# A change to a kernel

A Trainium2 kernel in raw Bass for eight cores. Each change is traced through the code before it is run; then its result is given, and at the end why.

## The inputs

From the reference program:

~~~python
kernel_name = 'mk_seq_postln_d1_jaxref_1024_450b25'
~~~

The reference program's inputs, by name, type and shape, before any split over the cores:

~~~text
L0_attn_input_tensor: float32 [8, 4096, 1024]
L0_attn_ln_gamma: float32 [1024]
L0_attn_ln_beta: float32 [1024]
L0_attn_W_in: float32 [1024, 4232]
L0_attn_b_in: float32 [4232]
L0_attn_A_log: float32 [8]
L0_attn_D_skip: float32 [8]
L0_attn_dt_bias: float32 [8]
L0_attn_W_out: float32 [2048, 1024]
L0_attn_b_out: float32 [1024]
L0_ffn_U1: float32 [1024, 256]
L0_ffn_V1: float32 [256, 4096]
L0_ffn_b1: float32 [4096]
L0_ffn_U2: float32 [4096, 256]
L0_ffn_V2: float32 [256, 1024]
L0_ffn_b2: float32 [1024]
~~~

## The kernel

This version passes the check below. Parts that the changes do not touch are left out, as marked.

~~~python
import numpy as np
from contextlib import ExitStack
import concourse.bass as bass
import concourse.mybir as mybir
from concourse.bass import AP
from concourse.bass_utils import run_bass_kernel_spmd
F32 = mybir.dt.float32
I32 = mybir.dt.int32
AF = mybir.ActivationFunctionType
ALU = mybir.AluOpType
D = 1024
SEQ = 4096
HEADS = 8
T = 512
NT = SEQ // T
NC = 4
EPS = 1e-5
RING = 6
WZ, WX, WO, WU2, WU1, WV1, WV2, WP = 0, 16, 32, 48, 56, 58, 66, 68
TZ, TX, TO = WZ, WX, WO
TP = 48
PAIR = {1: 4, 2: 5, 3: 3, 4: 0, 5: 1, 6: 6, 7: 2}
RAW = {1: 0, 2: 2, 6: 3}
COMB = {4: 0, 5: 1, 7: 2, 3: 3}
def build_nc():
    nc = bass.Bass("TRN2", target_bir_lowering=False)
    ctx = ExitStack()
    def din(name, shape):
        return nc.dram_tensor(name, shape, F32, kind="ExternalInput")
    dx = din("x", [SEQ, D])
    dxf = din("xf", [8, 128, SEQ])
    dw = din("wst", [84, 128, 1024])
# ... lines 33 to 50 left out
    dout = nc.dram_tensor("out", [SEQ, D], F32, kind="ExternalOutput")
    dscr = nc.dram_tensor("scr", [2, 8, T], F32, kind="Internal")
    dwt = nc.dram_tensor("wt", [64, 128, 1024], F32, kind="Internal")
    def sb(name, *shape):
        return ctx.enter_context(nc.sbuf_tensor(name, list(shape), F32))
    uT = [sb("uT0", 128, 8, T), sb("uT1", 128, 8, T)]
# ... lines 57 to 59 left out
    xs = [sb("xs0", 128, NC, 512), sb("xs1", 128, NC, 512)]
    M = [sb("M0", 128, 2, 2, 384), sb("M1", 128, 2, 2, 384)]
    W = sb("W", 128, 2, 384)
    abc = sb("abc", 128, 2, T)
    S = sb("S", 128, 4608)
    MV = [sb("MV0", 128, T), sb("MV1", 128, T)]
# ... lines 66 to 71 left out
    PT = sb("PT", 128, 2, T)
    Hs = sb("Hs", 128, 4, T)
    bxb = sb("bxb", 128, 2048)
    bob = sb("bob", 128, 1024)
    b2b = sb("b2b", 128, 1024)
# ... lines 77 to 102 left out
    wT = dtl
    su = [S[:, i * 1024:(i + 1) * 1024].rearrange("p (a b) -> p a b", a=4) for i in range(3)]
    sy = [S[:, 3072 + i * 512:3072 + (i + 1) * 512].rearrange("p (a b) -> p a b", a=2) for i in range(3)]
    hp = [S[:, 3072 + i * 768:3072 + (i + 1) * 768].rearrange("p (a b) -> p a b", a=3) for i in range(2)]
    tw = [S[:, i * 2048:(i + 1) * 2048].rearrange("p (a b) -> p a b", a=4) for i in range(2)]
    tw += [uT[1][:, i * 4:(i + 1) * 4, :] for i in range(2)]
    Wf = xst[1]
    Rb, Mb = xst[0][:, 0:512], xst[0][:, 512:1024]
    QT = PT
    PS = ctx.enter_context(nc.psum_tensor("PS", [128, 4096], F32))
    def ps(bank, n=512, off=0, p0=0, pn=128):
        return PS[p0:p0 + pn, bank * 512 + off:bank * 512 + off + n]
    def sem(name):
        return ctx.enter_context(nc.semaphore(name))
    pe_lnb, pe_dt, pe_bc, pe_z, pe_atm, pe_btm, pe_g = (
        sem(n) for n in ("pe_lnb", "pe_dt", "pe_bc", "pe_z", "pe_atm", "pe_btm", "pe_g"))
    pe_t, pe_p, pe_h, pe_q, pe_f, pe_xs, pe_y, pe_hinc, pe_o = (
        sem(n) for n in ("pe_t", "pe_p", "pe_h", "pe_q", "pe_f", "pe_xs", "pe_y", "pe_hinc", "pe_o"))
    pe_zp, pe_xp, pe_op = (sem(n) for n in ("pe_zp", "pe_xp", "pe_op"))
    v_u = sem("v_u")
    v_pro, v_st, v_dg, v_na, v_bc, v_a, v_stk, v_gb = (
        sem(n) for n in ("v_pro", "v_st", "v_dg", "v_na", "v_bc", "v_a", "v_stk", "v_gb"))
    v_x1T, v_e, v_mv, v_m, v_qt, v_xs, v_f, v_out, v_g, v_h, v_o, v_x1 = (
        sem(n) for n in ("v_x1T", "v_e", "v_mv", "v_m", "v_qt", "v_xs", "v_f", "v_out", "v_g", "v_h",
                         "v_o", "v_x1"))
    v_zc, v_xp, v_op, v_s3, v_sy, v_su, v_hp = (
        sem(n) for n in ("v_zc", "v_xp", "v_op", "v_s3", "v_sy", "v_su", "v_hp"))
    s_pro, s_l, s_w, s_z, s_e, s_mv, s_p, s_gelu, s_rm, s_uT, s_zc = (
        sem(n) for n in ("s_pro", "s_l", "s_w", "s_z", "s_e", "s_mv", "s_p", "s_gelu", "s_rm", "s_uT", "s_zc"))
    g_bw, g_b2, g_tw = (sem(n) for n in ("g_bw", "g_b2", "g_tw"))
    d_res, d_out, d_scr, d_r, d_xf, d_abc = (
        sem(n) for n in ("d_res", "d_out", "d_scr", "d_r", "d_xf", "d_abc"))
    d_xst = [sem("d_xst%d" % i) for i in range(2)]
    d_tl, d_ts = ([sem("%s%d" % (n, i)) for i in range(4)] for n in ("d_tl", "d_ts"))
    d_w = [sem("d_w%d" % i) for i in range(RING)]
    d_late, d_xf0 = sem("d_late"), sem("d_xf0")
    d_row = [sem("d_row%d" % i) for i in range(NC)]
    n_res, n_late = 12, 6
    d_ts_all = [16 * (6 + 4)] * 4
    def zbase(j, q):
        return 28 * (j - 1) + 7 * q
    def xbase(j, g):
        return 14 * (j - 1) + 7 * g
    def z_weights(j, q, ns):
        return [((dw, WZ + 4 * q + RAW[n]) if n in RAW else (dwt, TZ + 4 * q + COMB[n]), pe_zp, zbase(j, q) + n)
                for n in ns]
    def o_weights(j, q, ns):
        return [((dw, WO + 4 * q + RAW[n]) if n in RAW else (dwt, TO + 4 * q + COMB[n]), pe_op, zbase(j, q) + n)
                for n in ns]
    def x_weights(j, g, ns):
        out = []
        for n in ns:
            for h in range(2):
                if n in RAW:
                    place = (dw, WX + 8 * g + 4 * h + RAW[n])
                else:
                    place = (dwt, TX + 8 * g + 4 * h + COMB[n])
                out.append((place, pe_xp, xbase(j, g) + n))
        return out
    first, rest = (1, 2, 3, 4), (5, 6, 7)
    stream = []
    for q in range(4):
        stream += [((dw, WZ + 4 * q + 2 * kh + fh), pe_z, 4 * q + 2 * fh + 2) for fh in range(2) for kh in range(2)]
        stream += [((dw, WX + 8 * (q // 2) + 4 * h + 2 * kh + q % 2), pe_xs, 4 * q + 4)
               for kh in range(2) for h in range(2)]
        if q:
            stream += [((dw, WO + 4 * (q - 1) + i), pe_o, 4 * q) for i in range(4)]
    stream += [((dw, WO + 12 + i), pe_o, 16) for i in range(4)]
    n_first = len(stream)
    for j in range(1, NT + 1):
        if j < NT:
            stream += z_weights(j, 0, first + rest)
        stream += [((dw, WU1 + i), pe_p, 2 * j) for i in range(2)]
        for p in range(16):
            if p % 2 == 0:
                stream += [((dw, WV1 + p // 2), pe_h, 32 * (j - 1) + 2 * p + 4)]
            if p:
                stream += [((None, p - 1), pe_q, 16 * (j - 1) + p)]
        stream += [((None, 15), pe_q, 16 * j)]
        if j < NT:
            stream += x_weights(j, 0, (1,))
        stream += [((dw, WV2 + i), pe_f, 4 * j) for i in range(2)]
        if j < NT:
            stream += x_weights(j, 0, first[1:] + rest) + z_weights(j, 1, first + rest)
            stream += o_weights(j, 0, first + rest) + z_weights(j, 2, first + rest)
            stream += x_weights(j, 1, first + rest) + o_weights(j, 1, first + rest)
            stream += z_weights(j, 3, first + rest)
            stream += o_weights(j, 2, first + rest) + o_weights(j, 3, first + rest)
    landings, landed = [0] * RING, []
    for n, ((tensor, _), _, _) in enumerate(stream):
        landings[n % RING] += 16 if tensor else 32
        landed.append(landings[n % RING])
    def sync_program(e):
# ... lines 196 to 199 left out
        ):
            e.dma_start(out=dst, in_=src).then_inc(d_res, 16)
        for n, ((tensor, place), _, _) in enumerate(stream):
            if n == n_first:
                for i in range(4):
                    e.wait_ge(d_ts[i], d_ts_all[i])
            if n == RING:
                for dst, src in (
                    (mask[:], dmask.ap()), (Dbc[:], AP(ddsk, 0, [[0, 128], [1, 8]])),
                    (bxb[:], AP(dbx, 0, [[0, 128], [1, 2048]])), (bob[:], AP(dbo, 0, [[0, 128], [1, 1024]])),
                    (b2b[:], AP(db2, 0, [[0, 128], [1, 1024]])), (b1[:], db1.ap()),
                ):
                    e.dma_start(out=dst, in_=src).then_inc(d_late, 16)
            if n >= RING:
                _, done, count = stream[n - RING]
                e.wait_ge(done, count)
            if tensor is None:
                e.dma_start(out=ring[:, n % RING, 0:512],
                            in_=AP(dwt, (TP + place) * 131072, [[1024, 128], [1, 512]])).then_inc(d_w[n % RING], 16)
                e.dma_start(out=ring[:, n % RING, 512:896],
                            in_=AP(dw, (WP + place) * 131072, [[1024, 128], [1, 384]])).then_inc(d_w[n % RING], 16)
                continue
            e.dma_start(out=ring[:, n % RING], in_=AP(tensor, place * 131072, [[1024, 128], [1, 1024]])).then_inc(
                d_w[n % RING], 16)
        e.wait_ge(d_out, 16 * NC * NT)
    def tensor_program(e):
        taken = 0
        def slot():
            nonlocal taken
            n = taken
            taken += 1
            e.wait_ge(d_w[n % RING], landed[n])
            return ring[:, n % RING]
        def ln_broadcast(j):
            e.wait_ge(v_dg, j + 1)
            if j == 1:
                e.wait_ge(v_h, 3)
            elif j:
                e.wait_ge(v_f, 4 * (j - 1))
            e.matmul(ps(6), ones[:, 0:128], Wf[:, 0:512], start=True, stop=True)
            e.matmul(ps(7), ones[:, 0:128], Wf[:, 512:1024], start=True, stop=True).then_inc(pe_lnb, 1)
        def dt_and_bc(j):
            if j == 0:
                for k in range(8):
                    e.wait_ge(s_uT, k + 1)
                    dt = e.matmul(ps(6, p0=32 * (k % 4), pn=8), wdt[:, k, :], uT[0][:, k, :], start=(k < 4), stop=(k >= 4))
                    bc = e.matmul(ps(7), wbc[:, k, :], uT[0][:, k, :], start=(k == 0), stop=(k == 7))
                dt.then_inc(pe_dt, 1)
                bc.then_inc(pe_bc, 1)
                return
            e.wait_ge(s_uT, 8 * j + 8)
            e.wait_ge(v_h, 8 * j)
            for k in range(8):
                mm = e.matmul(ps(6, p0=32 * (k % 4), pn=8), wdt[:, k, :], uT[j % 2][:, k, :], start=(k < 4), stop=(k >= 4))
            mm.then_inc(pe_dt, 1)
            for k in range(8):
                mm = e.matmul(ps(7), wbc[:, k, :], uT[j % 2][:, k, :], start=(k == 0), stop=(k == 7))
            mm.then_inc(pe_bc, 1)
        def z_group(q):
            for i in range(4):
                n = 4 * q + i
                if i % 2 == 0:
                    w = [slot(), slot()]
                if i >= 2 or q == 1:
                    e.wait_ge(s_z, n - 1)
                elif q >= 2:
                    e.wait_ge(v_o, 4 * (q - 2) + 3)
                for k in range(8):
                    o = (k % 4) * 256 + (i % 2) * 128
                    mm = e.matmul(ps(i % 2), w[k // 4][:, o:o + 128], uT[0][:, k, :], start=(k == 0), stop=(k == 7))
                mm.then_inc(pe_z, 1)
        def operand(n, a, combined, k, half):
            if n in (1, 2):
                return a[:, k + half * (n - 1), 0:256]
            if n in (5, 7):
                return a[:, k + (half if n == 7 else 0), 256:512]
            return combined[{4: 0, 3: 1, 6: 2}[n]][:, k, :]
        def z_product(j, q, n):
            a, x = ((0, 2) if q == 3 else (2, 0))
            bank = a if n in (1, 3, 5, 7) else x
            sc, vc = 16 * (j - 1) + 4 * q, 12 * (j - 1) + 3 * q
            if n == 3 and q == 0:
                e.wait_ge(v_su, j)
            if n == 5 and q == 0:
                e.wait_ge(v_s3, j)
            if n >= 3:
                done, count = {3: (s_zc, sc + 1), 4: (v_zc, vc + 1), 5: (s_zc, sc + 2),
                               6: (s_zc, sc + 3), 7: (v_zc, vc + 2)}[n]
                e.wait_ge(done, count)
            elif q == 0 and j == 1:
                e.wait_ge(v_o, 16)
            elif q == 0:
                e.wait_ge(v_op, zbase(j, 0) - 2 + n)
            elif q == 1:
                e.wait_ge(v_xp, xbase(j, 0) + 5 + n)
            else:
                e.wait_ge(v_op, zbase(j, q - 2) + 5 + n)
            w = slot()
            for i in range(2):
                for k in range(4):
                    mm = e.matmul(ps(bank, 256, i * 256), w[:, k * 256 + i * 128:k * 256 + (i + 1) * 128],
                                  operand(n, uT[j % 2], su, k, 4), start=(n in (1, 2, 4) and i == 0 and k == 0),
                                  stop=(k == 3), skip_group_check=True)
            mm.then_inc(pe_zp, 1)
        def x_product(j, g, n):
            bank = 0 if n in (1, 3, 5, 7) else 2
            if n >= 3:
                e.wait_ge(v_xp, xbase(j, g) + n - 2)
            elif g and n == 1:
                e.wait_ge(v_zc, 12 * (j - 1) + 9)
            elif g:
                e.wait_ge(s_zc, 16 * (j - 1) + 12)
            w = [slot(), slot()]
            for i in range(2):
                for k in range(4):
                    mm = e.matmul(ps(bank + i), operand(n, uT[j % 2], su, k, 4)[:, i * 128:(i + 1) * 128],
                                  w[k // 2][:, (k % 2) * 512:(k % 2 + 1) * 512], start=(n in (1, 2, 4) and k == 0),
                                  stop=(k == 3), skip_group_check=True)
            mm.then_inc(pe_xp, 1)
        def o_product(j, q, n):
            a, x = ((0, 2) if q in (0, 3) else (2, 0))
# ... lines 321 to 338 left out
            for i in range(2):
                for k in range(2):
                    mm = e.matmul(ps(bank + i), operand(n, sz[q % 2], sy, k, 2)[:, i * 128:(i + 1) * 128],
                                  w[:, k * 512:(k + 1) * 512], start=(n in (1, 2, 4) and k == 0),
                                  stop=(k == 1), skip_group_check=True)
            mm.then_inc(pe_op, 1)
        def chain(j):
            e.wait_ge(v_bc, j + 1)
# ... lines 347 to 361 left out
        def ffn(j):
            x1T = uT[j % 2]
            e.wait_ge(v_x1, 4 * j + 4)
            for f in range(8):
                if f >= 4:
                    e.wait_ge(v_x1T, 8 * j + f - 3)
                elif f in (0, 2) and j + 1 < NT:
                    done, count = (v_zc, 12 * j + 3) if f == 0 else (s_zc, 16 * j + 4)
                    e.wait_ge(done, count)
                for c in range(NC):
                    mm = e.transpose(ps(f % 4, 128, c * 128), r[:, c, f * 128:(f + 1) * 128], ident[:])
                mm.then_inc(pe_t, 1)
            w = [slot(), slot()]
            if j + 1 < NT:
                e.wait_ge(v_gb, j + 2)
            for mt in range(2):
# ... lines 378 to 384 left out
            def hidden(m):
                if m % 4 == 0:
                    w1[m // 4] = slot()
                if m >= 4:
                    e.wait_ge(s_gelu, 32 * j + m - 3)
                for k in range(2):
                    o = (m % 4) * 256 + k * 128
                    mm = e.matmul(ps(m % 4), w1[m // 4][:, o:o + 128], PT[:, k, :], start=(k == 0), stop=(k == 1))
                mm.then_inc(pe_h, 1)
            def second(p):
                w = slot()
                e.wait_ge(v_hp, 16 * j + p + 1)
                for n in (1, 2, 7, 3, 4, 5, 6):
                    o = PAIR[n] * 128
                    mm = e.matmul(ps(4 + (n - 1) // 2, 256, (n - 1) % 2 * 256), w[:, o:o + 128],
                                  operand(n, Hs[:, 2 * (p % 2):2 * (p % 2) + 2], hp[p % 2], 0, 1)
                                  if n in (1, 2, 5, 7) else hp[p % 2][:, {4: 0, 3: 1, 6: 2}[n], :],
                                  start=(p == 0 and n in (1, 3, 5, 7)), stop=(p == 15), skip_group_check=True)
                mm.then_inc(pe_q, 1)
            hidden(0)
            hidden(1)
            for p in range(1, 16):
                hidden(2 * p)
                hidden(2 * p + 1)
                second(p - 1)
            second(15)
        def ffn_out(j):
            w = [slot(), slot()]
            e.wait_ge(v_qt, j + 1)
            for c in range(NC):
                if c >= 2:
                    e.wait_ge(v_f, 4 * j + c - 1)
                for n2 in range(2):
                    for k2 in range(2):
                        mm = e.matmul(ps(4 + 2 * (c % 2) + n2), QT[:, k2, c * 128:(c + 1) * 128],
                                      w[k2][:, n2 * 512:(n2 + 1) * 512], start=(k2 == 0), stop=(k2 == 1))
                mm.then_inc(pe_f, 1)
        def x_group(q):
            w = [slot(), slot(), slot(), slot()]
            for c in range(NC):
                n = 4 * q + c
                if c >= 2 or q == 1:
                    e.wait_ge(v_xs, n - 1)
                elif q >= 2:
                    e.wait_ge(v_o, 4 * (q - 2) + 4)
                for k in range(8):
                    mm = e.matmul(ps(2 + c % 2), uT[0][:, k, c * 128:(c + 1) * 128],
                                  w[k // 2][:, (k % 2) * 512:(k % 2 + 1) * 512], start=(k == 0), stop=(k == 7))
                mm.then_inc(pe_xs, 1)
        def ssm(j, q, b):
            n = 8 * j + 2 * q + b
            X, m, ts = xs[q % 2], M[q % 2], slice(b * 256, (b + 1) * 256)
            if j:
                e.wait_ge(v_xp, xbase(j, q // 2) + ((2, 7) if q % 2 == 0 else (6, 5))[b])
            else:
                e.wait_ge(v_xs, 4 * q + 2 * b + 2)
            e.wait_ge(v_m, n + 1)
            if n % 8:
                e.wait_ge(v_g, n)
            elif j:
                e.wait_ge(v_f, 4 * j)
            else:
                e.wait_ge(v_gb, 1)
            for hh in range(2):
                for pt in range(2):
                    pc = slice(hh * 256 + pt * 128, hh * 256 + (pt + 1) * 128)
                    e.matmul(ps(4 + hh, 256, pt * 256), X[:, 2 * b, pc], m[:, b, hh, 0:256],
                             start=(pt == 0), stop=False, skip_group_check=True)
                    e.matmul(ps(4 + hh, 128, pt * 256 + 128), X[:, 2 * b + 1, pc], m[:, b, hh, 256:384],
                             start=False, stop=False, skip_group_check=True)
            e.wait_ge(v_mv, 4 * j + q + 1)
            if n:
                e.wait_ge(v_h, n)
            for pt in range(2):
                for hh in range(2):
                    hp = slice(hh * 64, (hh + 1) * 64)
                    mm = e.matmul(ps(4 + hh, 256, pt * 256), hS[hp, q, pt * 128:(pt + 1) * 128], MV[q % 2][hp, ts],
                                  start=False, stop=True, skip_group_check=True)
            mm.then_inc(pe_y, 1)
            e.wait_ge(g_bw, 4 * j + q + 1)
            if j + 1 < NT and (q, b) == ((0, 0) if j else (1, 1)):
                e.wait_ge(s_rm, j + 2)
            for s in range(2):
                for hh in range(2):
                    mm = e.matmul(ps(6, 256, 0, hh * 64, 64), Bw[q % 2][:, 2 * b + s, hh, :],
                                  X[:, 2 * b + s, hh * 256:(hh + 1) * 256], start=(s == 0), stop=(s == 1))
            mm.then_inc(pe_hinc, 1)
        def o_group(q):
            w = [slot(), slot(), slot(), slot()]
            for c in range(NC):
                n = 4 * q + c
                e.wait_ge(v_g, 2 * q + c // 2 + 1)
                if c >= 2 or q == 3:
                    e.wait_ge(v_o, n - 1)
                elif c == 0:
                    e.wait_ge(s_z, 4 * (q + 1) + 4)
                else:
                    e.wait_ge(v_xs, 4 * (q + 1) + 4)
                for n2 in range(2):
                    for kk in range(4):
                        o = (kk % 2) * 512
                        mm = e.matmul(ps(2 * (c % 2) + n2), sz[q % 2][:, kk, c * 128:(c + 1) * 128],
                                      w[kk // 2 * 2 + n2][:, o:o + 512], start=(kk == 0), stop=(kk == 3))
                mm.then_inc(pe_o, 1)
        e.wait_ge(d_res, 16 * n_res)
        ln_broadcast(0)
        dt_and_bc(0)
        z_group(0)
        chain(0)
        x_group(0)
        z_group(1)
        ssm(0, 0, 0)
        x_group(1)
        ssm(0, 0, 1)
        o_group(0)
        z_group(2)
        ssm(0, 1, 0)
        x_group(2)
        ln_broadcast(1)
        ssm(0, 1, 1)
        o_group(1)
        z_group(3)
        ssm(0, 2, 0)
        x_group(3)
        ssm(0, 2, 1)
        ssm(0, 3, 0)
        o_group(2)
        ssm(0, 3, 1)
        o_group(3)
        for j in range(1, NT):
            dt_and_bc(j)
            for n in first + rest:
                z_product(j, 0, n)
            chain(j)
            ffn(j - 1)
            x_product(j, 0, 1)
            ffn_out(j - 1)
            x_product(j, 0, 2)
            x_product(j, 0, 3)
            if j + 1 < NT:
                ln_broadcast(j + 1)
            for n in first[3:] + rest:
                x_product(j, 0, n)
# ... lines 528 to 557 left out
            for n in first + rest:
                o_product(j, 3, n)
        ffn(NT - 1)
        ffn_out(NT - 1)
    def vector_program(e):
        e.memset(hS[:], 0.0)
# ... lines 564 to 578 left out
        def ln_rows(c, done):
            e.drain()
            for i in range(2):
                for h in range(2):
                    e.bn_stats(bst[:, c + i, h, :], r[:, c + i, h * 512:(h + 1) * 512])
            e.drain()
            for i in range(2):
                e.bn_aggr(mv[:, c + i, :], bst[:, c + i, :, :].rearrange("p a b -> p (a b)"))
            rsqrt(slice(c, c + 2))
            for i in range(c, c + 2):
                e.tensor_scalar(r[:, i, :], r[:, i, :], mv[:, i, 0:1], rs[:, i:i + 1],
                                ALU.subtract, ALU.mult).then_inc(done, 1)
        def row_stats(j, c):
            if j:
                e.wait_ge(d_xst[c % 2], 16 * (2 * (j - 1) + c // 2 + 1))
                rows = xst[c % 2][:]
            else:
                e.wait_ge(d_row[c], 16)
                rows = r[:, c, :]
            for i in range(2):
                st = e.bn_stats(bst[:, c, i, :], rows[:, i * 512:(i + 1) * 512])
            if j:
                st.then_inc(v_st, 1)
        def row_scales(j):
            e.drain()
            for c in range(NC):
                e.bn_aggr(mv[:, c, :], bst[:, c, :, :].rearrange("p a b -> p (a b)"))
            rsqrt(slice(0, NC))
            e.scalar_tensor_tensor(nm[:], mv[:, :, 0], -1.0, rs[:], ALU.mult, ALU.mult)
            e.drain()
        def row_diagonals(j):
            if j == 0:
                e.wait_ge(d_res, 16 * n_res)
            e.drain()
            for c in range(NC):
                e.tensor_scalar_mul(Wf[:, c * 128:(c + 1) * 128], ident[:], rs[:, c:c + 1])
            for c in range(NC):
                dg = e.tensor_scalar_mul(Wf[:, 512 + c * 128:512 + (c + 1) * 128], ident[:], nm[:, c:c + 1])
            dg.then_inc(v_dg, 1)
        def ln1(j):
            for c in range(NC):
                row_stats(j, c)
            row_scales(j)
            row_diagonals(j)
# ... lines 623 to 654 left out
        def columns(j):
# ... lines 656 to 666 left out
            e.drain().then_inc(v_gb, 1)
        def differences(j, q):
            n = 4 * j + q
            m = M[q % 2]
            e.wait_ge(d_abc, 16 * (n + 1))
            if n >= 2:
                e.wait_ge(pe_y, 2 * n - 2)
            for b in range(2):
                for hh in range(2):
                    h, t0 = 2 * q + hh, b * 256
                    e.tensor_scalar(m[:, b, hh, 0:256], abc[:, hh, t0:t0 + 256],
                                    atm[:, 2 * b, 32 + h:33 + h], 0.0, ALU.subtract, ALU.min)
                    dif = e.tensor_scalar(m[:, b, hh, 256:384], abc[:, hh, t0 + 128:t0 + 256],
                                          atm[:, 2 * b + 1, 32 + h:33 + h], 0.0, ALU.subtract, ALU.min)
            dif.then_inc(v_e, 1)
        def masks(j, q, b):
            n = 4 * j + q
            m = M[q % 2]
            e.drain()
            for hh in range(2):
                h = 2 * q + hh
                e.tensor_scalar_mul(W[:, hh, 0:256], Gm[:, b, 0:256], atm[:, 2 * b, h:h + 1])
                e.tensor_scalar_mul(W[:, hh, 256:384], Gm[:, b, 256:384], atm[:, 2 * b + 1, h:h + 1])
            e.drain()
            if b == 0:
                e.wait_ge(s_e, n + 1)
            e.tensor_tensor(m[:, b], m[:, b], W[:], ALU.mult)
            e.drain()
            for hh in range(2):
                h = 2 * q + hh
                for o in (0, 256):
                    dd = e.scalar_tensor_tensor(m[:, b, hh, o:o + 128], ident[:], Dbc[:, h:h + 1],
                                                m[:, b, hh, o:o + 128], ALU.mult, ALU.add)
            dd.then_inc(v_m, 1)
        def carries(j, q):
            e.wait_ge(s_mv, 4 * j + q + 1)
            e.tensor_copy(el[q % 2][:], MV[q % 2][:, 255:512:256])
            e.drain()
            e.tensor_tensor(MV[q % 2][:], MV[q % 2][:], C2[:], ALU.mult).then_inc(v_mv, 1)
        def all_masks(j, q):
            differences(j, q)
            carries(j, q)
            masks(j, q, 0)
            masks(j, q, 1)
        def xs_out(j, q, c):
            n = 16 * j + 4 * q + c
            e.wait_ge(pe_xs, n + 1)
            if c == 0 and 4 * j + q >= 2:
                e.wait_ge(pe_hinc, 2 * (4 * j + q) - 2)
            e.tensor_tensor(xs[q % 2][:, c, :], ps(2 + c % 2), bxb[:, q * 512:(q + 1) * 512],
                            ALU.add).then_inc(v_xs, 1)
        def gate(j, q, b):
            n = 8 * j + 2 * q + b
            ts = slice(b * 256, (b + 1) * 256)
            e.wait_ge(pe_y, n + 1)
            e.wait_ge(s_z, 16 * j + 4 * q + 4)
            e.tensor_tensor(sz[q % 2][:, :, ts], PS[:, 2048:3072].rearrange("p (a b) -> p a b", a=4),
                            sz[q % 2][:, :, ts], ALU.mult).then_inc(v_g, 1)
            e.wait_ge(pe_hinc, n + 1)
            e.scalar_tensor_tensor(hS[:, q, :], hS[:, q, :], el[q % 2][:, b:b + 1], ps(6, 256),
                                   ALU.mult, ALU.add).then_inc(v_h, 1)
        def z_add(j, q, n):
            z = sz[q % 2]
            e.wait_ge(pe_zp, zbase(j, q) + n)
            e.wait_ge(s_zc, 16 * (j - 1) + 4 * q + {2: 1, 5: 3, 6: 2}[n])
            a, x = ((0, 2) if q == 3 else (2, 0))
            p = ps(a if n == 5 else x).rearrange("p (a b) -> p a b", a=2)
            dst = {2: z[:, 0:2, 0:256], 5: z[:, 2:4, 256:512], 6: z[:, 2:4, 0:256]}[n]
            e.tensor_tensor(dst, p, dst, ALU.add).then_inc(v_zc, 1)
        def x_sum(j, g, n):
            e.wait_ge(pe_xp, xbase(j, g) + n)
            bank = 0 if n in (1, 3, 5, 7) else 2
            p = PS[:, bank * 512:(bank + 2) * 512].rearrange("p (a b) -> p a b", a=2)
            fh, c = {1: (0, 0), 2: (0, 0), 3: (1, 0), 4: (1, 2), 5: (1, 2), 6: (1, 0), 7: (0, 2)}[n]
            dst = xs[fh][:, c:c + 2, :]
            if n in (1, 3, 4, 7):
                bias = bxb[:, (2 * g + fh) * 512:(2 * g + fh + 1) * 512]
                for i in range(2):
                    ev = e.tensor_tensor(dst[:, i, :], p[:, i, :], bias, ALU.add)
# ... lines 746 to 749 left out
        def o_sum(j, q, n):
            e.wait_ge(pe_op, zbase(j, q) + n)
            a, x = ((0, 2) if q in (0, 3) else (2, 0))
            bank = a if n in (1, 3, 5, 7) else x
            p = PS[:, bank * 512:(bank + 2) * 512].rearrange("p (a b) -> p a b", a=2)
            c = 2 if n in (4, 5, 7) else 0
            d = 0 if n in (1, 2, 7) else 512
            dst = r[:, c:c + 2, d:d + 512]
            e.drain()
            e.tensor_tensor(dst, p, dst, ALU.add).then_inc(v_op, 1)
        def y_parts(j, q):
            z = sz[q % 2]
            a11, a12, a21, a22 = z[:, 0:2, 0:256], z[:, 2:4, 0:256], z[:, 0:2, 256:512], z[:, 2:4, 256:512]
            if 4 * (j - 1) + q:
                e.wait_ge(pe_op, zbase(j, q) - 1)
            e.drain()
            e.tensor_tensor(sy[0], a21, a22, ALU.add)
            e.drain()
            e.tensor_tensor(sy[1], sy[0], a11, ALU.subtract)
            e.tensor_tensor(a21, a11, a21, ALU.subtract)
            e.drain()
            e.tensor_tensor(sy[2], a12, sy[1], ALU.subtract).then_inc(v_sy, 1)
        def scaled(j, i):
            u = uT[j % 2][:, 2 * i:2 * i + 2, :]
            e.tensor_tensor(u, u, Rb.unsqueeze(1).broadcast_to([128, 2, 512]), ALU.mult)
            e.drain()
            e.tensor_tensor(u, u, Mb.unsqueeze(1).broadcast_to([128, 2, 512]), ALU.add).then_inc(v_u, 1)
        def u_part(j, i):
            u = uT[j % 2]
            if i == 0:
# ... lines 780 to 783 left out
                else:
                    e.wait_ge(pe_zp, zbase(j, 0))
                e.tensor_tensor(su[0], u[:, 0:4, 256:512], u[:, 4:8, 256:512], ALU.add)
            elif i == 1:
# ... lines 788 to 792 left out
        def residual(j):
            if j:
                e.wait_ge(d_r, 16 * j)
            for c in range(NC):
                e.scalar_tensor_tensor(r[:, c, :], r[:, c, :], 2.0, bob[:], ALU.mult, ALU.add)
            e.drain()
        def o_out(j, q, c):
            e.wait_ge(pe_o, 16 * j + 4 * q + c + 1)
            e.tensor_tensor(r[:, c, :], PS[:, 2 * (c % 2) * 512:2 * (c % 2) * 512 + 1024], r[:, c, :],
                            ALU.add).then_inc(v_o, 1)
        def ffn_sum(j, c):
            e.wait_ge(pe_f, 4 * j + c + 1)
            e.wait_ge(g_b2, 4 * j + c + 1)
            b0 = 2048 + 1024 * (c % 2)
            e.drain()
            e.tensor_tensor(r[:, c, :], PS[:, b0:b0 + 1024], r[:, c, :], ALU.add).then_inc(v_f, 1)
        def x1_copies(j):
            for f in range(8):
                e.wait_ge(pe_t, 8 * j + f + 1)
                e.tensor_copy(uT[j % 2][:, f, :], ps(f % 4)).then_inc(v_x1T, 1)
        def hidden_parts(j, p):
            h, o = Hs[:, 2 * (p % 2):2 * (p % 2) + 2], hp[p % 2]
            a11, a12, a21, a22 = h[:, 0, 0:256], h[:, 1, 0:256], h[:, 0, 256:512], h[:, 1, 256:512]
            e.wait_ge(s_gelu, 32 * j + 2 * p + 2)
            if 16 * j + p >= 2:
                e.wait_ge(pe_q, 16 * j + p - 1)
            e.tensor_tensor(o[:, 0], a21, a22, ALU.add)
            e.drain()
            e.tensor_tensor(o[:, 1], o[:, 0], a11, ALU.subtract)
            e.tensor_tensor(a21, a11, a21, ALU.subtract)
            e.drain()
            e.tensor_tensor(o[:, 2], a12, o[:, 1], ALU.subtract).then_inc(v_hp, 1)
        def q_copies(j):
            e.wait_ge(pe_q, 16 * (j + 1))
            def p(n):
                return ps(4 + (n - 1) // 2, 256, (n - 1) % 2 * 256)
# ... lines 829 to 837 left out
            e.tensor_tensor(q12, p(4), q12, ALU.add)
            e.drain()
            e.tensor_tensor(q22, p(4), q22, ALU.add)
            e.tensor_tensor(q12, p(6), q12, ALU.add)
            e.drain().then_inc(v_qt, 1)
        ln1(0)
        e.tensor_add(bdt[:], bdt[:], dtb[:])
        e.wait_ge(s_pro, 1)
        e.tensor_scalar_mul(Acol[:], Acol[:], -1.0)
        e.wait_ge(s_rm, 1)
        e.wait_ge(d_xf0, 16)
        for i in range(4):
            scaled(0, i)
        steps(0)
        columns(0)
        all_masks(0, 0)
        for c in range(NC):
            xs_out(0, 0, c)
        gate(0, 0, 0)
        all_masks(0, 1)
        for c in range(NC):
            xs_out(0, 1, c)
        gate(0, 0, 1)
        residual(0)
        for c in range(NC):
            o_out(0, 0, c)
        ln1(1)
        gate(0, 1, 0)
        all_masks(0, 2)
        for c in range(NC):
            xs_out(0, 2, c)
        gate(0, 1, 1)
        e.drain()
        for c in range(NC):
            o_out(0, 1, c)
        gate(0, 2, 0)
        all_masks(0, 3)
        e.wait_ge(s_rm, 2)
        e.wait_ge(d_xf, 16)
        for c in range(NC):
            xs_out(0, 3, c)
            scaled(1, c)
        gate(0, 2, 1)
        gate(0, 3, 0)
        e.drain()
        for c in range(NC):
            o_out(0, 2, c)
        gate(0, 3, 1)
        for i in range(3):
            u_part(1, i)
        e.drain()
        for c in range(NC):
            o_out(0, 3, c)
            if c == 1:
                ln_rows(0, v_x1)
        for j in range(1, NT):
            steps(j)
            ln_rows(2, v_x1)
            z_add(j, 0, 5)
            z_add(j, 0, 6)
            columns(j)
            x1_copies(j - 1)
            differences(j, 0)
            hidden_parts(j - 1, 0)
            carries(j, 0)
            hidden_parts(j - 1, 1)
            masks(j, 0, 0)
            hidden_parts(j - 1, 2)
            masks(j, 0, 1)
            hidden_parts(j - 1, 3)
            differences(j, 1)
            for i in range(4):
                hidden_parts(j - 1, 4 + i)
                if j + 1 < NT:
                    row_stats(j + 1, i)
            hidden_parts(j - 1, 8)
            if j + 1 < NT:
                row_scales(j + 1)
            hidden_parts(j - 1, 9)
            if j + 1 < NT:
                row_diagonals(j + 1)
            for p in range(10, 16):
                hidden_parts(j - 1, p)
# ... lines 921 to 930 left out
            x_sum(j, 0, 4)
            carries(j, 1)
            masks(j, 1, 0)
            x_sum(j, 0, 5)
            masks(j, 1, 1)
            x_sum(j, 0, 6)
            if j + 1 < NT:
                e.wait_ge(s_rm, j + 2)
                e.wait_ge(d_xf, 16 * (j + 1))
# ... lines 940 to 1013 left out
    def scalar_program(e):
        def ln_copies(j):
            e.wait_ge(pe_lnb, j + 1)
            e.activation(Rb, ps(6), AF.Identity)
            e.activation(Mb, ps(7), AF.Identity).then_inc(s_rm, 1)
        def affine(j):
            for f in range(8):
                e.wait_ge(v_u, 4 * j + f // 2 + 1)
                e.activation(uT[j % 2][:, f, :], uT[j % 2][:, f, :], AF.Identity, scale=gam[:, f:f + 1],
                             bias=bet[:, f:f + 1]).then_inc(s_uT, 1)
        def silu(q):
            for i in range(4):
                ft = 4 * q + i
                e.wait_ge(pe_z, ft + 1)
                e.activation(sz[q % 2][:, i, :], ps(i % 2), AF.Silu, bias=bz[:, ft:ft + 1]).then_inc(s_z, 1)
        def z_put(j, q, n):
            z = sz[q % 2]
            e.wait_ge(pe_zp, zbase(j, q) + n)
            a, x = ((0, 2) if q == 3 else (2, 0))
            p = ps(x if n == 4 else a).rearrange("p (a b) -> p a b", a=2)
            dst = {1: z[:, 0:2, 0:256], 3: z[:, 2:4, 0:256], 4: z[:, 2:4, 256:512], 7: z[:, 0:2, 256:512]}[n]
            e.activation(dst, p, AF.Identity).then_inc(s_zc, 1)
        def z_silu(j, q):
            e.wait_ge(v_zc, 12 * (j - 1) + 3 * q + 3)
            e.drain()
            for i in range(4):
                ft = 4 * q + i
                z = sz[q % 2][:, i, :]
                e.activation(z, z, AF.Silu, bias=bz[:, ft:ft + 1]).then_inc(s_z, 1)
        def exps(j, q):
            n = 4 * j + q
            e.wait_ge(d_abc, 16 * (n + 1))
            if n >= 2:
                e.wait_ge(pe_y, 2 * n - 2)
            for hh in range(2):
                hp = slice(hh * 64, (hh + 1) * 64)
                mvx = e.activation(MV[q % 2][hp, :], abc[hp, hh, :], AF.Exp)
            mvx.then_inc(s_mv, 1)
            e.wait_ge(v_e, n + 1)
            mf = M[q % 2][:].rearrange("p a b c -> p (a b c)")
            e.activation(mf, mf, AF.Exp).then_inc(s_e, 1)
        def softplus(j):
            e.wait_ge(v_na, j + 1)
            e.activation(dtl, dtn, AF.Exp)
            e.drain()
            e.activation(dtl, dtl, AF.Ln, bias=ones[64:72, 0:1]).then_inc(s_l, 1)
        def step_weights(j):
            e.wait_ge(v_a, j + 1)
            for b in range(2):
                bs = slice(b * 256, (b + 1) * 256)
                wx = e.activation(wT[:, bs], aT[:, bs], AF.Exp, scale=-1.0, bias=aT[:, b * 256 + 255:b * 256 + 256])
            wx.then_inc(s_w, 1)
        def hidden(j):
            for mt in range(2):
                e.wait_ge(pe_p, 2 * j + mt + 1)
                e.activation(PT[:, mt, :], ps(4 + mt), AF.Identity).then_inc(s_p, 1)
            for m in range(32):
                n = 32 * j + m
                e.wait_ge(pe_h, n + 1)
                if n >= 4:
                    e.wait_ge(pe_q, n // 2 - 1)
                e.activation(Hs[:, m % 4], ps(m % 4), AF.Gelu_apprx_tanh, bias=b1[:, m:m + 1]).then_inc(s_gelu, 1)
        e.dma_start(out=uT[0][:], in_=AP(dxf, 0, [[SEQ, 128], [128 * SEQ, 8], [1, T]])).then_inc(d_xf0, 16)
        e.wait_ge(d_res, 16 * n_res)
        e.activation(Acol[:], Acol[:], AF.Exp).then_inc(s_pro, 1)
        ln_copies(0)
        affine(0)
        softplus(0)
        step_weights(0)
        silu(0)
        exps(0, 0)
        silu(1)
        exps(0, 1)
        silu(2)
        exps(0, 2)
        ln_copies(1)
        silu(3)
        exps(0, 3)
        affine(1)
        for j in range(1, NT):
            softplus(j)
            z_put(j, 0, 1)
            step_weights(j)
            for n in (3, 4, 7):
                z_put(j, 0, n)
            z_silu(j, 0)
            exps(j, 0)
            hidden(j - 1)
            exps(j, 1)
            if j + 1 < NT:
                ln_copies(j + 1)
            for n in (1, 3, 4, 7):
                z_put(j, 1, n)
            z_silu(j, 1)
            for n in (1, 3, 4, 7):
                z_put(j, 2, n)
            z_silu(j, 2)
            if j + 1 < NT:
                affine(j + 1)
            exps(j, 2)
            exps(j, 3)
            for n in (1, 3, 4, 7):
                z_put(j, 3, n)
            z_silu(j, 3)
        hidden(NT - 1)
    def gpsimd_program(e):
        def load_rows(j, c):
            if c < 2:
                if j > 1:
                    e.wait_ge(v_st, 4 * (j - 2) + c + 3)
                e.wait_ge(v_u, 4 * j)
                e.wait_ge(pe_lnb, j)
            elif c >= 2:
                e.wait_ge(v_st, 4 * (j - 1) + c - 1)
            e.dma_start(out=xst[c % 2][:], in_=AP(dx, (j * T + c * 128) * D, [[D, 128], [1, D]])).then_inc(
                d_xst[c % 2], 16)
        def load_features(j):
            if j >= 2:
                e.wait_ge(pe_p, 2 * (j - 1))
            else:
                for i in range(2, 4):
                    e.wait_ge(d_ts[i], d_ts_all[i])
            e.dma_start(out=uT[j % 2][:], in_=AP(dxf, j * T, [[SEQ, 128], [128 * SEQ, 8], [1, T]])).then_inc(d_xf, 16)
        def spread(j, q):
            n = 4 * j + q
            if n:
                e.wait_ge(v_e, n)
                e.wait_ge(s_mv, n)
            e.dma_start(out=abc[:], in_=AP(dscr, (j % 2) * 8 * T + 2 * q * T, [[0, 128], [T, 2], [1, T]])).then_inc(
                d_abc, 16)
        def weighted_b(j, q):
            n = 4 * j + q
            if q == 0:
                e.wait_ge(v_gb, j + 1)
            if n >= 2:
                e.wait_ge(pe_hinc, 2 * n - 2)
            for c in range(NC):
                for hh in range(2):
                    h = 64 + 2 * q + hh
                    bw = e.tensor_scalar(Bw[q % 2][:, c, hh, :], Btm[:, c, :], atm[:, c, h:h + 1], None, ALU.mult)
            bw.then_inc(g_bw, 1)
        def parts(i):
            place = 4 * (i // 2) * 131072 + i % 2 * 512
            raw = AP(dw, place, [[1024, 128], [131072, 4], [1, 512]])
            if i < 24:
                return raw, [AP(dwt, place, [[1024, 128], [131072, 4], [1, 512]])]
            return raw, [AP(dwt, (TP + 4 * (i - 24)) * 131072 + c * 128, [[1024, 128], [131072, 4], [1, 128]])
                         for c in range(4)]
        def load_part(i):
            if i >= 4:
                e.wait_ge(d_ts[i % 4], 16 * (i // 4))
            e.dma_start(out=tw[i % 4], in_=parts(i)[0]).then_inc(d_tl[i % 4], 16)
        def combine(i):
            t = tw[i % 4]
            if i + 2 < 28:
                load_part(i + 2)
            e.wait_ge(d_tl[i % 4], 16 * (i // 4 + 1))
            e.tensor_tensor(t[:, 0], t[:, 1], t[:, 0], ALU.subtract)
            e.tensor_tensor(t[:, 1], t[:, 3], t[:, 1], ALU.subtract).then_inc(g_tw, 1)
            e.wait_ge(g_tw, 3 * i + 1)
            e.tensor_tensor(t[:, 3], t[:, 3], t[:, 0], ALU.subtract).then_inc(g_tw, 1)
            e.wait_ge(g_tw, 3 * i + 2)
            e.tensor_tensor(t[:, 2], t[:, 2], t[:, 3], ALU.subtract).then_inc(g_tw, 1)
            e.wait_ge(g_tw, 3 * i + 3)
            stores = parts(i)[1]
            for c, out in enumerate(stores):
                src = t if len(stores) == 1 else t[:, c].rearrange("p (a b) -> p a b", a=4)
                e.dma_start(out=out, in_=src).then_inc(d_ts[i % 4], 16)
        def spread_first(j):
            e.wait_ge(v_a, j + 1)
            e.dma_start(out=dscr.ap()[j % 2], in_=aT[:]).then_inc(d_scr, 16)
            e.wait_ge(d_scr, 16 * (j + 1))
            spread(j, 0)
        def store(j):
            for c in range(NC):
                e.wait_ge(v_out, 4 * j + c + 1)
                e.dma_start(out=AP(dout, (j * T + c * 128) * D, [[D, 128], [1, D]]), in_=r[:, c, :]).then_inc(d_out, 16)
        def load_residual(j):
            e.wait_ge(d_out, 16 * NC * j)
            e.dma_start(out=r[:], in_=AP(dx, j * T * D, [[D, 128], [128 * D, NC], [1, D]])).then_inc(d_r, 16)
        def add_b2(j):
            e.wait_ge(pe_t, 8 * (j + 1))
            for c in range(NC):
                e.tensor_tensor(r[:, c, :], r[:, c, :], b2b[:], ALU.add).then_inc(g_b2, 1)
        for c in range(NC):
            e.dma_start(out=r[:, c, :], in_=AP(dx, c * 128 * D, [[D, 128], [1, D]])).then_inc(d_row[c], 16)
        load_part(0)
        load_part(1)
        spread_first(0)
        weighted_b(0, 0)
        spread(0, 1)
        load_rows(1, 0)
        load_rows(1, 1)
        weighted_b(0, 1)
        for i in range(0, 12):
            combine(i)
        spread(0, 2)
        for i in range(12, 18):
            combine(i)
        load_rows(1, 2)
        load_rows(1, 3)
        weighted_b(0, 2)
        for i in range(18, 28):
            combine(i)
        load_features(1)
        spread(0, 3)
        weighted_b(0, 3)
        for j in range(1, NT):
            spread_first(j)
            weighted_b(j, 0)
            spread(j, 1)
            add_b2(j - 1)
            if j + 1 < NT:
                load_features(j + 1)
                for c in range(NC):
                    load_rows(j + 1, c)
            weighted_b(j, 1)
            spread(j, 2)
            store(j - 1)
            load_residual(j)
            weighted_b(j, 2)
            spread(j, 3)
            weighted_b(j, 3)
        add_b2(NT - 1)
        store(NT - 1)
    with nc.Block("mamba_ffn", no_gpsimd_drain=True) as B:
        B.tensor(tensor_program)
# ... lines 1241 to 1246 left out
def _prep_shared(L0_attn_W_in, L0_attn_b_in, L0_attn_A_log, L0_attn_D_skip,
# ... lines 1248 to 1261 left out
    wp = np.zeros((16, 128, 1024), np.float32)
    for i, (kh, fh) in enumerate(((0, 0), (1, 0), (1, 1))):
        wp[:, :, i * 128:(i + 1) * 128] = up[:, kh, :, fh, :]
    v2 = f(L0_ffn_V2).reshape(2, 128, 1024)
    m["wst"] = c(np.concatenate([wz, wx, wo, u2, u1, v1, v2, wp], axis=0))
# ... lines 1267 to 1307 left out
~~~

## The check

Each version is built for the chip and then run in the instruction-level simulator with its race detector on. The run must end, and the outputs must be finite and agree with the reference within bounds. A version can fail by a data race, a semaphore race, a deadlock, NaN or inf, wrong values, a read of memory that it has not written, or a refusal by the build. The simulator fills memory that was never written with NaN and refuses most reads of bytes that still belong to an earlier tile.

## Change 1, to the kernel above

~~~diff
--- before.py
+++ after.py
@@ -118,7 +118,7 @@
         sem(n) for n in ("pe_lnb", "pe_dt", "pe_bc", "pe_z", "pe_atm", "pe_btm", "pe_g"))
     pe_t, pe_p, pe_h, pe_q, pe_f, pe_xs, pe_y, pe_hinc, pe_o = (
         sem(n) for n in ("pe_t", "pe_p", "pe_h", "pe_q", "pe_f", "pe_xs", "pe_y", "pe_hinc", "pe_o"))
-    pe_zp, pe_xp, pe_op = (sem(n) for n in ("pe_zp", "pe_xp", "pe_op"))
+    pe_zp, pe_xp, pe_op, pe_xw = (sem(n) for n in ("pe_zp", "pe_xp", "pe_op", "pe_xw"))
     v_u = sem("v_u")
     v_pro, v_st, v_dg, v_na, v_bc, v_a, v_stk, v_gb = (
         sem(n) for n in ("v_pro", "v_st", "v_dg", "v_na", "v_bc", "v_a", "v_stk", "v_gb"))
@@ -163,8 +163,9 @@
     stream = []
     for q in range(4):
         stream += [((dw, WZ + 4 * q + 2 * kh + fh), pe_z, 4 * q + 2 * fh + 2) for fh in range(2) for kh in range(2)]
-        stream += [((dw, WX + 8 * (q // 2) + 4 * h + 2 * kh + q % 2), pe_xs, 4 * q + 4)
-               for kh in range(2) for h in range(2)]
+        for i in range(4):
+            place = (dw, WX + 8 * (q // 2) + 4 * (i % 2) + 2 * (i // 2) + q % 2)
+            stream += [(place, pe_xw, 3 * q + i + 1) if i < 3 else (place, pe_xs, 4 * q + 4)]
         if q:
             stream += [((dw, WO + 4 * (q - 1) + i), pe_o, 4 * q) for i in range(4)]
     stream += [((dw, WO + 12 + i), pe_o, 16) for i in range(4)]
@@ -233,7 +234,7 @@
         def ln_broadcast(j):
             e.wait_ge(v_dg, j + 1)
             if j == 1:
-                e.wait_ge(v_h, 3)
+                e.wait_ge(v_h, 5)
             elif j:
                 e.wait_ge(v_f, 4 * (j - 1))
             e.matmul(ps(6), ones[:, 0:128], Wf[:, 0:512], start=True, stop=True)
@@ -260,8 +261,10 @@
                 n = 4 * q + i
                 if i % 2 == 0:
                     w = [slot(), slot()]
-                if i >= 2 or q == 1:
+                if i >= 2:
                     e.wait_ge(s_z, n - 1)
+                elif q == 1:
+                    e.wait_ge(v_xs, i + 1)
                 elif q >= 2:
                     e.wait_ge(v_o, 4 * (q - 2) + 3)
                 for k in range(8):
@@ -420,17 +423,22 @@
                                       w[k2][:, n2 * 512:(n2 + 1) * 512], start=(k2 == 0), stop=(k2 == 1))
                 mm.then_inc(pe_f, 1)
         def x_group(q):
-            w = [slot(), slot(), slot(), slot()]
-            for c in range(NC):
-                n = 4 * q + c
-                if c >= 2 or q == 1:
-                    e.wait_ge(v_xs, n - 1)
-                elif q >= 2:
-                    e.wait_ge(v_o, 4 * (q - 2) + 4)
-                for k in range(8):
-                    mm = e.matmul(ps(2 + c % 2), uT[0][:, k, c * 128:(c + 1) * 128],
-                                  w[k // 2][:, (k % 2) * 512:(k % 2 + 1) * 512], start=(k == 0), stop=(k == 7))
-                mm.then_inc(pe_xs, 1)
+            for k in range(8):
+                if k % 2 == 0:
+                    w = slot()
+                for c in range(NC):
+                    if k == 0 and c < 2:
+                        e.wait_ge(s_z, 4 * q + 3 + c)
+                    elif k == 0 and c == 2 and q == 1:
+                        e.wait_ge(v_xs, 4)
+                    elif k == 0 and c == 2 and q >= 2:
+                        e.wait_ge(v_o, 4 * (q - 2) + 4)
+                    mm = e.matmul(ps(c), uT[0][:, k, c * 128:(c + 1) * 128], w[:, k % 2 * 512:(k % 2 + 1) * 512],
+                                  start=(k == 0), stop=(k == 7))
+                    if k % 2 == 1 and c == NC - 1 and k < 7:
+                        mm.then_inc(pe_xw, 1)
+                    if k == 7:
+                        mm.then_inc(pe_xs, 1)
         def ssm(j, q, b):
             n = 8 * j + 2 * q + b
             X, m, ts = xs[q % 2], M[q % 2], slice(b * 256, (b + 1) * 256)
@@ -462,7 +470,7 @@
                                   start=False, stop=True, skip_group_check=True)
             mm.then_inc(pe_y, 1)
             e.wait_ge(g_bw, 4 * j + q + 1)
-            if j + 1 < NT and (q, b) == ((0, 0) if j else (1, 1)):
+            if j + 1 < NT and (q, b) == ((0, 0) if j else (2, 1)):
                 e.wait_ge(s_rm, j + 2)
             for s in range(2):
                 for hh in range(2):
@@ -477,7 +485,7 @@
                 if c >= 2 or q == 3:
                     e.wait_ge(v_o, n - 1)
                 elif c == 0:
-                    e.wait_ge(s_z, 4 * (q + 1) + 4)
+                    e.wait_ge(v_xs, 4 * (q + 1) + 2)
                 else:
                     e.wait_ge(v_xs, 4 * (q + 1) + 4)
                 for n2 in range(2):
@@ -500,12 +508,12 @@
         z_group(2)
         ssm(0, 1, 0)
         x_group(2)
-        ln_broadcast(1)
         ssm(0, 1, 1)
         o_group(1)
         z_group(3)
         ssm(0, 2, 0)
         x_group(3)
+        ln_broadcast(1)
         ssm(0, 2, 1)
         ssm(0, 3, 0)
         o_group(2)
@@ -713,7 +721,7 @@
             e.wait_ge(pe_xs, n + 1)
             if c == 0 and 4 * j + q >= 2:
                 e.wait_ge(pe_hinc, 2 * (4 * j + q) - 2)
-            e.tensor_tensor(xs[q % 2][:, c, :], ps(2 + c % 2), bxb[:, q * 512:(q + 1) * 512],
+            e.tensor_tensor(xs[q % 2][:, c, :], ps(c), bxb[:, q * 512:(q + 1) * 512],
                             ALU.add).then_inc(v_xs, 1)
         def gate(j, q, b):
             n = 8 * j + 2 * q + b
@@ -853,32 +861,50 @@
         all_masks(0, 0)
         for c in range(NC):
             xs_out(0, 0, c)
+        all_masks(0, 1)
         gate(0, 0, 0)
-        all_masks(0, 1)
         for c in range(NC):
             xs_out(0, 1, c)
         gate(0, 0, 1)
         residual(0)
-        for c in range(NC):
-            o_out(0, 0, c)
-        ln1(1)
+        o_out(0, 0, 0)
+        differences(0, 2)
+        o_out(0, 0, 1)
+        carries(0, 2)
+        masks(0, 2, 0)
+        o_out(0, 0, 2)
+        masks(0, 2, 1)
+        o_out(0, 0, 3)
+        row_stats(1, 0)
+        row_stats(1, 1)
         gate(0, 1, 0)
-        all_masks(0, 2)
         for c in range(NC):
             xs_out(0, 2, c)
         gate(0, 1, 1)
         e.drain()
+        o_out(0, 1, 0)
+        differences(0, 3)
+        o_out(0, 1, 1)
+        carries(0, 3)
+        masks(0, 3, 0)
+        o_out(0, 1, 2)
+        masks(0, 3, 1)
+        o_out(0, 1, 3)
+        row_stats(1, 2)
+        row_stats(1, 3)
+        row_scales(1)
+        row_diagonals(1)
+        gate(0, 2, 0)
         for c in range(NC):
-            o_out(0, 1, c)
-        gate(0, 2, 0)
-        all_masks(0, 3)
+            xs_out(0, 3, c)
+        gate(0, 2, 1)
         e.wait_ge(s_rm, 2)
         e.wait_ge(d_xf, 16)
-        for c in range(NC):
-            xs_out(0, 3, c)
-            scaled(1, c)
-        gate(0, 2, 1)
+        scaled(1, 0)
+        scaled(1, 1)
         gate(0, 3, 0)
+        scaled(1, 2)
+        scaled(1, 3)
         e.drain()
         for c in range(NC):
             o_out(0, 2, c)
@@ -1082,13 +1108,13 @@
         step_weights(0)
         silu(0)
         exps(0, 0)
+        exps(0, 1)
         silu(1)
-        exps(0, 1)
+        exps(0, 2)
         silu(2)
-        exps(0, 2)
+        exps(0, 3)
+        silu(3)
         ln_copies(1)
-        silu(3)
-        exps(0, 3)
         affine(1)
         for j in range(1, NT):
             softplus(j)
@@ -1210,13 +1236,13 @@
         spread(0, 2)
         for i in range(12, 18):
             combine(i)
+        spread(0, 3)
         load_rows(1, 2)
         load_rows(1, 3)
         weighted_b(0, 2)
         for i in range(18, 28):
             combine(i)
         load_features(1)
-        spread(0, 3)
         weighted_b(0, 3)
         for j in range(1, NT):
             spread_first(j)
~~~

### Trace

1. The diff, hunk by hunk.
   - A new semaphore, `pe_xw`.
   - The X weights in `stream` are released by `pe_xw` at 3q+i+1 for i<3, then by `pe_xs` at 4q+4.
   - `ln_broadcast(1)` waits `v_h` 5 instead of 3.
   - `z_group(1)`, i<2, waits `v_xs` i+1 instead of `s_z`.
   - `x_group` becomes k-outer over banks 0-3 and takes one ring slot at a time.
   - `ssm` moves its `s_rm` wait from (1,1) to (2,1).
   - `o_group`, c=0, waits `v_xs` 4(q+1)+2.
   - `ln_broadcast(1)` moves behind `x_group(3)`.
   - `xs_out` reads `ps(c)`.
   - The vector prologue is reordered: masks, row stats and `scaled(1,*)`.
   - The scalar prologue runs the exps one q earlier and puts `ln_copies(1)` after `silu(3)`.
   - Pool issues `spread(0, 3)` before `load_rows(1, 2)`.

2. Weight order and ring. Old places came from kh outer, h inner: offsets 4h+2kh = 0, 4, 2, 6. The new `4 * (i % 2) + 2 * (i // 2)` gives 0, 4, 2, 6, so `w` at k//2 matches. `pe_xw` rises at k=1, 3, 5 with c=3, three times per group: 1, 2, 3 for q=0, 7, 8, 9 for q=2, 10, 11, 12 for q=3. The last tile leaves on `pe_xs` 4q+4, raised at k=7, c=3. The Trainium skill's tensor-engine page says matmuls complete in program order, so each count covers every earlier read of its slot. PE takes z0 x0 z1 x1 o0 z2 x2 o1 z3 x3 o2 o3, which is the stream order. At most four slots are held at once against RING=6.

3. Accumulation. Four groups are open at once, in banks 0, 1, 2, 3. The PSUM page of the Trainium skill limits the `first_mm` clearing to one 2 KiB bank, so `start=(k == 0)` in one bank leaves the others alone. Each output is 512 fp32, one whole bank.

4. Banks 0 and 1 entering `x_group(q)`. `z_group(q)` last wrote bank 0 at i=2 and bank 1 at i=3; `silu` reads them and raises `s_z` to 4q+3 and 4q+4. The waits `4 * q + 3 + c` are 3, 4 for q=0 and 15, 16 for q=3. Could `chain(0)`, partly left out, be in these banks? After `chain(j)`, `ffn` transposes into bank 1 with no wait specific to chain, and `ssm` waits `v_gb` for banks 4 and 5, which suggests chain is elsewhere; its own banks are unseen and carry no finding.

5. Banks 2 and 3 entering `x_group`. q=0: first use among the printed lines. q=1: `v_xs` 4 means all `xs_out(0,0,*)` are done. q=2, 3: `v_o` 4 and 8 mean all outputs of `o_group(q-2)` are read; that group's c=1 had waited `v_xs` 8 or 12, covering the X reads before it.

6. Who may write after `x_group`?
   - `z_group(1)` needs `v_xs` 1 for bank 0 and 2 for bank 1, exactly the readers of `ps(0)` and `ps(1)`.
   - `o_group(0)` c=0 writes banks 0, 1 on `v_xs` 6 and c=1 writes banks 2, 3 on 8; `o_group(2)` uses 14 and 16.
   - The dropped `s_z` wait there is implied by `x_group`'s own `s_z` waits.
   - `o_group(3)` keeps `v_o` 11 and 12. `z_group(2)` waits `v_o` 3 after `o_group(0)`.

   Every reuse has its reader's count.

7. Does the exp order deadlock? `exps(0,1)` needs `d_abc` 32 and `v_e` 2. `spread(0,1)` needs `v_e` 1 and `s_mv` 1. `differences(0,1)` follows `xs_out(0,0,*)`, which needs `x_group(0)` and so `s_z` 4 from `silu(0)`, already ahead on scalar. `exps(0,2)` needs `pe_y` 2 and `v_e` 3; `differences(0,2)` follows `o_out(0,0,0)`, which needs `v_xs` 6, so `s_z` 7 and 8 from `silu(1)`, ahead. `exps(0,3)` needs `v_e` 4 behind `o_out(0,1,0)`, which needs `v_xs` 10, so `silu(2)`, ahead. No cycle.

8. Pool. `spread(0,3)` waits `v_e` 3 and `s_mv` 3, so `abc` has no reader left. `load_rows(1,2)` and `(1,3)` wait `v_st` 1 and 2, from `row_stats(1,0)` and `(1,1)`, which sit before `gate(0,1,0)` and need only earlier loads. `weighted_b(0,2)` then gives `g_bw` 3 for `ssm(0,2,0)`; nothing before it needs 3. `row_stats(1,2)` waits `d_xst[0]` 32, issued earlier on Pool.

9. The layer-norm broadcast and bank 6. `ssm(0,2,0)` writes bank 6; `gate(0,2,0)` reads it and raises `v_h` to 5, which `ln_broadcast(1)` awaits. `row_diagonals(1)` stands before that gate, so `v_dg` 2 is reachable. The next write of bank 6 is `ssm(0,2,1)`, which waits `s_rm` 2 from `ln_copies(1)`. Scalar reaches it after `silu(3)`, whose z products precede on PE. `Rb` lies in `xst[0]`: `row_stats(1,2)` read it before `v_dg` 2. `Wf` lies in `xst[1]`: `row_diagonals` drains after `row_stats(1,3)`.

10. Vector read-after-write without the old drains. `gate(0,0,0)` writes `hS` and `gate(0,0,1)` reads it with only four `xs_out` between; the masks with their drains moved away. Is it stale? The second gate waits `pe_y` 2, and `ssm(0,0,1)` raises that only after `e.wait_ge(v_h, n)` with n=1, so the write has completed. The pairs (0,1), (0,2) and (0,3) close through `v_h` 3, 5, 7.

11. Buffers reused early. `carries(0,2)` rewrites `el[0]` after `gate(0,0,1)` and the drain in `residual`; `carries(0,3)` rewrites `el[1]` after `gate(0,1,1)` and `e.drain()`. `M[0]` and `MV[0]` wait `pe_y` 2, `M[1]` and `MV[1]` wait `pe_y` 4. `W` is fenced by the drain opening `masks`. `r` is drained before each later round of `o_out`. `sz[0]` is rewritten by `silu(2)` after PE has passed `o_group(0)`.

12. The tail. `scaled(1,0)` waits `s_rm` 2 and `d_xf` 16; `gate(0,2,1)` before it needs `pe_hinc` 6, hence `s_rm` 2, with no vector work outstanding. `load_features(1)` on Pool precedes only `weighted_b(0,3)`, whose `pe_hinc` 4 is already met by `ssm(0,1,1)`. `o_group(2)` follows `ssm(0,3,0)`, which needs `v_g` 6 from `gate(0,2,1)` and `g_bw` 4. `gate(0,3,0)` then supplies `v_g` 7 and `v_h` 7 for `ssm(0,3,1)`. `dt_and_bc(1)` still has `s_uT` 16 and `v_h` 8. No hang.

13. Forecast: a pass. The riskiest new access is `x_group` writing banks 0 and 1, shared with z and o. It is closed by `e.wait_ge(s_z, 4 * q + 3 + c)` on entry and by the `v_xs` waits in `z_group` and `o_group` on exit. What remains is the unseen body of `chain`.

Verdict before the run: it passes the check (chance of passing: 88 in 100).

### Result

The version passed the check. It also gave the right result on a Trainium2 chip.

## Why change 1 passed

A near version deadlocked:

~~~text
DeadlockException: Deadlock detected!
simulate(): machine quiescent with 5 timeline(s) still parked — deadlock:
  Core 0: PL waits for DVE, DVE waits for PL.
  Core 0: PL is stuck at I-19388 (EventSemaphore, just before kernel.py:1149): v_st (Sem122) is 0 and must be >= 1. DVE I-9596 (BNStats, kernel.py:607) would add 1, but comes 47 instructions after I-9549, where DVE is stuck; 27 more instructions would add to it.
  Core 0: DVE is stuck at I-9549 (EventSemaphore, just before kernel.py:685): d_abc (Sem167) is 48 and must be >= 64. PL I-19394 (DMACopy, kernel.py:1163) would add 16, but comes 6 instructions after I-19388, where PL is stuck; 28 more instructions would add to it.
[cut]
~~~

From that version to this one:

~~~diff
--- before.py
+++ after.py
@@ -876,4 +876,6 @@
         masks(0, 2, 1)
         o_out(0, 0, 3)
+        row_stats(1, 0)
+        row_stats(1, 1)
         gate(0, 1, 0)
         for c in range(NC):
@@ -889,5 +891,8 @@
         masks(0, 3, 1)
         o_out(0, 1, 3)
-        ln1(1)
+        row_stats(1, 2)
+        row_stats(1, 3)
+        row_scales(1)
+        row_diagonals(1)
         gate(0, 2, 0)
         for c in range(NC):
@@ -1232,7 +1237,7 @@
         for i in range(12, 18):
             combine(i)
+        spread(0, 3)
         load_rows(1, 2)
         load_rows(1, 3)
-        spread(0, 3)
         weighted_b(0, 2)
         for i in range(18, 28):
~~~

The place most easily broken is the Pool–DVE ring around `spread(0, 3)`. On DVE, `differences(0, 3)` waits `d_abc` for 16·(3+1) = 64, and only `spread(0, 3)` brings it there. On Pool, `load_rows(1, 2)` waits `v_st` for 4·0+2−1 = 1, raised by `row_stats(1, 0)`. Both engines run their waits in program order.

In the near version Pool's program had `load_rows(1, 2)` before `spread(0, 3)`, and DVE's had the row statistics that raise `v_st`, those of j=1 inside `ln1(1)`, after `differences(0, 3)`. Its message shows the ring: Pool parked on `v_st` at 0 needing 1, DVE parked on `d_abc` at 48 needing 64. The missing Pool DMA is 6 instructions further on, the missing BNStats 47.

The passing version cuts it twice. `row_stats(1, 0)` and `row_stats(1, 1)` precede `gate(0, 1, 0)`, hence `differences(0, 3)`; and `spread(0, 3)` precedes `load_rows(1, 2)`, needing only `v_e` 3 and `s_mv` 3. By the code either cut alone opens this ring; neither alone was run. In the starting kernel `spread(0, 3)` stood later still, but `ln1(1)` preceded `all_masks(0, 2)`. The rule, that no cycle of waits may cross program order, comes from the code and the message.

The trace in hindsight. The forecast was right. Step 8 decided it: `load_rows` waits `v_st` 1 and 2 "from `row_stats(1,0)` and `(1,1)`, which sit before `gate(0,1,0)`", and `spread(0,3)` needs only 3 and 3. It did not state the other half, DVE's `d_abc` 64 in `differences(0, 3)`, and step 13 named the bank reuse of `x_group` as the riskiest place instead. Step 4 rested on left-out `chain`; the pass shows no conflict there in the simulator, and the separate chip run gave the right result.

To carry over. When per-engine programs are reordered, and row statistics or loads move past a stage, pair each moved wait with its producer on the other engine and check that the two producers do not each sit behind the other's wait, as with `d_abc` and `v_st` here.
